# A change to a kernel

A Trainium2 kernel in Tile for eight cores. Each change is traced through the code before it is run; then its result is given, and at the end why.

## The inputs

From the reference program:

~~~python
kernel_name = 'mk_macaron_d1_jaxref_r4_3ccc56'
~~~

The reference program's inputs, by name, type and shape, before any split over the cores:

~~~text
L0_attn_x: bfloat16 [8, 512, 256]
L0_attn_wq_w: bfloat16 [256, 256]
L0_attn_wk_w: bfloat16 [256, 256]
L0_attn_wv_w: bfloat16 [256, 256]
L0_attn_q_norm_w: bfloat16 [256]
L0_attn_k_norm_w: bfloat16 [256]
L0_attn_alpha_w: bfloat16 [1, 16384]
L0_attn_theta_w: bfloat16 [1, 16384]
L0_attn_eta_w: bfloat16 [1, 16384]
L0_attn_mem_w0: bfloat16 [512, 256]
L0_attn_mem_w1: bfloat16 [256, 512]
L0_attn_mem_ln_w: bfloat16 [256]
L0_ffn_router_w: bfloat16 [256, 8]
L0_ffn_router_b: bfloat16 [8]
L0_ffn_sw1: bfloat16 [256, 512]
L0_ffn_sb1: bfloat16 [512]
L0_ffn_sw2: bfloat16 [512, 256]
L0_ffn_sb2: bfloat16 [256]
L0_ffn_rw1: bfloat16 [8, 256, 512]
L0_ffn_rb1: bfloat16 [8, 512]
L0_ffn_rw2: bfloat16 [8, 512, 256]
L0_ffn_rb2: bfloat16 [8, 256]
~~~

## The kernel

This version passes the check below. Parts that the changes do not touch are left out, as marked.

~~~python
from concourse import mybir
from concourse.masks import make_identity
BF = mybir.dt.bfloat16
F32 = mybir.dt.float32
I32 = mybir.dt.int32
ALU = mybir.AluOpType
ACT = mybir.ActivationFunctionType
AX = mybir.AxisListType.X
G8 = [list(range(8))]
AXES = ("core_a", "core_b", "hbm")
NCH = 8
MAGIC = 1585592812.0 + 30000.0
# ... lines 13 to 19 left out
def kernel(tc, ins, outs):
    nc = tc.nc
    out = outs[0]
    I = lambda n: ins["L0_" + n][:]
    V, S, P, T = nc.vector, nc.scalar, nc.gpsimd, nc.tensor
    with tc.sbuf_pool(name="const", bufs=1) as cp, tc.sbuf_pool(name="wk", bufs=1) as wk, \
            tc.sbuf_pool(name="wk2", bufs=2) as wk2, tc.sbuf_pool(name="sm", bufs=2) as sm, \
            tc.psum_pool(name="ps", bufs=1) as pp:
        UPT = ["hps", "ysum"]
        def ct(shape, dt, name):
# ... lines 30 to 69 stand in the diff
        V.memset(onesD[:], 1.0 / 256)
        onesf = ct([128, 128], F32, "onesf")
        V.memset(onesf[:], 1.0)
        ones1 = ct([1, 128], BF, "ones1")
        V.memset(ones1[:], 1.0)
# ... lines 75 to 78 left out
        mhalf = ct([128, 1], F32, "mhalf")
        V.memset(mhalf[:], -0.5)
        phalf = ct([128, 1], F32, "phalf")
        V.memset(phalf[:], 0.5)
        def rsq(dst, src, scale, eps, n):
# ... lines 84 to 167 stand in the diff
            mx = sm.tile([128, 8], F32, name="mx")
# ... lines 169 to 175 stand in the diff
            den = sm.tile([128, 8], F32, name="den")
            V.tensor_scalar(out=den[:], in0=th[:], scalar1=-1.0, scalar2=1.0, op0=ALU.mult, op1=ALU.add)
            V.reciprocal(den[:], den[:])
            ex = sm.tile([128, 8], F32, name="ex")
# ... lines 180 to 218 stand in the diff
        nrm_all = [ct([128, 8, 2], F32, f"nrm{t}") for t in range(NCH)]
        dln_all = [ct([128, 8, 2], F32, f"dln{t}") for t in range(NCH)]
        kk_all = [ct([128, 2048], BF, f"kka{t}") for t in range(NCH)]
        kT_all = [t_[:, 0:1024].rearrange("p (k R n) -> p k R n", k=2, R=8) for t_ in kk_all]
        ktm_all = [t_[:, 1024:2048].rearrange("p (b d) -> p b d", b=4) for t_ in kk_all]
# ... lines 224 to 229 left out
        fX = [kk_all[j][:].rearrange("p (R d) -> p R d", R=8) for j in range(4)]
        shared = [t_[:] for t_ in nrm_all + dln_all + kk_all + yr + dyT_all + dytm_all + sc_all + [fW0, fW1]]
        X1 = ct([128, 4, 256], F32, "X1")
        ktm = ct([128, 4, 256], BF, "ktm")
# ... lines 234 to 237 left out
        xn2Ts = ct([128, 4, 2, 128], BF, "xn2Ts")
        beta = ct([128, 8], F32, "beta")
        eta = ct([128, 8], F32, "eta")
        cth = ct([128, 8], F32, "cth")
        with tc.collective(replica_groups=G8, shared_outs=shared, sems=70) as cc:
            semi = [0]
            def bc(dst, src, acq, **kw):
                s_ = cc.sems[semi[0]]
                semi[0] += 1
                n = cc.remote_dma_broadcast_einops(dst, src, remote_sem=s_, **kw)
                cc.wait_inc(s_, n, acquire=[acq])
            def rms_a(nm, j, dn):
                ps = dn([128, 256], F32, "pj")
                for k in range(2):
                    T.matmul(ps[:], lhsT=xn2Ts[:, j, k, :], rhs=wT[nm][:, k, :], start=(k == 0), stop=(k == 1))
                th = wk.tile([128, 256], F32, name="pth")
                S.activation(th[:], ps[:], ACT.Tanh, scale=0.5)
                return ps, th
            def rms_b(ps, th):
                u = sm.tile([128, 256], F32, name="pu_")
                V.scalar_tensor_tensor(out=u[:], in0=th[:], scalar=1.0, in1=ps[:], op0=ALU.add, op1=ALU.mult)
                return u
            def rms_c(u):
                ms = sm.tile([128, 1], F32, name="ms")
                jk = wk.tile([128, 256], BF, name="junk")
                S.activation(jk[:], u[:], ACT.Square, accum_out=ms[:])
                return ms
            def rms_d(ms):
                r = sm.tile([128, 1], F32, name="pr")
                rsq(r[:], ms[:], 1.0 / 256, 4e-6, 1)
                return r
# ... lines 269 to 387 stand in the diff
            eh = 1e-6
            import struct
            bits = struct.unpack("<I", struct.pack("<f", eh))[0]
            hi_ = struct.unpack("<f", struct.pack("<I", bits & 0xFFFF0000))[0]
            V.memset(epsr[:], eh - hi_)
            V.memset(epsr[0:1], hi_)
            E = None
            Sx = lnS = None
            clip = None
            HAs = hps = None
            def b2_(a):
# ... lines 399 to 407 stand in the diff
                ct_ = cth[:, t:t + 1]
                last = t == NCH - 1
                kTt = kT_all[t]
                if t == 0:
                    hps = pp.tile([128, 512], F32, name="hps", tag="hps")
                    for h in range(2):
                        for k in range(2):
                            T.matmul(hps[64 * h:64 * h + 64, 0:256], lhsT=Wb[:, 64 * k:64 * k + 64], rhs=kTt[:, k, 4 * h:4 * h + 4, :].rearrange("p b n -> p (b n)"), start=(k == 0), stop=(k == 1))
                    Hc = hps[:, 0:256]
                else:
                    Hs = wk2.tile([128, 256], F32, name="Hs")
                    V.scalar_tensor_tensor(out=Hs[:], in0=hps[:, 256:512], scalar=clip[:], in1=HAs[:], op0=ALU.mult, op1=ALU.add)
                    Hc = Hs[:]
                    Wn = wk2.tile([128, 512], BF, name="Wb")
                    V.scalar_tensor_tensor(out=Wn[:, 256:512], in0=gp[:, 256:512], scalar=clip[:], in1=A[:, 256:512], op0=ALU.mult, op1=ALU.add)
                tT = wk2.tile([128, 256], F32, name="tT")
                S.activation(tT[:], Hc, ACT.Tanh, scale=0.5)
                uT = wk2.tile([128, 256], BF, name="uT")
                V.scalar_tensor_tensor(out=uT[:], in0=tT[:], scalar=1.0, in1=Hc, op0=ALU.add, op1=ALU.mult)
                W1T = Wb if t == 0 else Wn
                ysend = wk2.tile([128, 8, 2, 64], BF, name="ysend")
# ... lines 429 to 445 left out
                if t > 0:
# ... lines 447 to 454 left out
                    lnS, Wb, lnM = lnSn, Wn, lnN
# ... lines 456 to 471 left out
                V.tensor_tensor(out=L2[:], in0=cln[:], in1=lnM[:], op=ALU.mult)
                ncln = sm.tile([128, 2], F32, name="ncln")
                V.tensor_scalar(out=ncln[:], in0=cln[:], scalar1=-1.0, scalar2=None, op0=ALU.mult)
                LA = wk.tile([128, 2, 64], F32, name="LA")
                L2b = wk.tile([128, 2, 128], BF, name="L2b")
                cVK = wk.tile([128, 2, 64], F32, name="cVK")
                for k in range(2):
                    V.tensor_scalar(out=LA[:, k, :], in0=VK[:, t, k, :], scalar1=cln[:, k:k + 1], scalar2=None, op0=ALU.mult)
                    S.activation(L2b[:, k, :], onesD[:], ACT.Copy, scale=L2[:, k:k + 1])
                if t > 0:
                    S.activation(cG[:, 256:512], gp[:, 256:512], ACT.Copy, scale=clip[:])
                    Mn = wk2.tile([128, 512], F32, name="M")
                    P.tensor_tensor(out=Mn[:], in0=A[:], in1=cG[:], op=ALU.add)
                    if E is None:
                        Sn = cG
                    else:
                        Sn = wk2.tile([128, 512], F32, name="Sn")
                        P.tensor_tensor(out=Sn[:], in0=E[:], in1=cG[:], op=ALU.add)
                    Sx, M = Sn, Mn
                sg = wk2.tile([128, 256], F32, name="sg")
                V.tensor_scalar(out=sg[:], in0=t2[:], scalar1=0.5, scalar2=0.5, op0=ALU.mult, op1=ALU.add)
                htm = wk2.tile([128, 4, 2, 64], BF, name="htm")
# ... lines 494 to 500 stand in the diff
                yv = ysum[:, 0:128].rearrange("p (k n) -> p k n", k=2)
                y2 = wk.tile([128, 2, 64], BF, name="y2")
                S.activation(y2[:], yv, ACT.Square)
                lay = wk.tile([128, 2, 64], BF, name="lay")
                V.tensor_tensor(out=lay[:], in0=LA[:], in1=yv, op=ALU.mult)
                T.matmul(S1, lhsT=onesD[:], rhs=y2[:, 0, :], start=False, stop=False)
                T.matmul(S1, lhsT=onesD[:], rhs=y2[:, 1, :], start=False, stop=True)
                for k in range(2):
                    T.matmul(S2, lhsT=L2b[:, k, :], rhs=y2[:, k, :], start=(k == 0), stop=(k == 1))
                for k in range(2):
                    T.matmul(S3, lhsT=onesD[:], rhs=lay[:, k, :], start=(k == 0), stop=(k == 1))
                L2y = wk.tile([128, 2, 64], F32, name="L2y")
# ... lines 513 to 519 stand in the diff
                V.scalar_tensor_tensor(out=q2[:], in0=q1[:], scalar=-1.0 / (RC * RC), in1=S1, op0=ALU.mult, op1=ALU.mult)
                V.scalar_tensor_tensor(out=q3[:], in0=q2[:], scalar=RP, in1=q2[:], op0=ALU.add, op1=ALU.mult)
                V.scalar_tensor_tensor(out=r[:], in0=q3[:], scalar=RQ, in1=z0[:], op0=ALU.add, op1=ALU.mult)
                p_, r2, q_, r3, t_ = map(st64, ("p_", "r2", "q_", "r3", "t_"))
                u1 = wk.tile([128, 2, 64], F32, name="u1")
                u2 = wk.tile([128, 2, 64], F32, name="u2")
                V.tensor_tensor(out=p_[:], in0=r[:], in1=S2, op=ALU.mult)
                V.tensor_tensor(out=r2[:], in0=r[:], in1=r[:], op=ALU.mult)
                P.tensor_tensor(out=u2[:], in0=LA[:], in1=b2_(r[:]), op=ALU.mult)
                V.tensor_tensor(out=q_[:], in0=p_[:], in1=S3, op=ALU.subtract)
                V.tensor_tensor(out=r3[:], in0=r2[:], in1=r[:], op=ALU.mult)
                V.tensor_tensor(out=u1[:], in0=L2y[:], in1=b2_(r2[:]), op=ALU.mult)
                V.tensor_tensor(out=t_[:], in0=q_[:], in1=r3[:], op=ALU.mult)
                V.tensor_tensor(out=u1[:], in0=u2[:], in1=u1[:], op=ALU.subtract)
                v_ = wk.tile([128, 2, 64], F32, name="v_")
                V.tensor_tensor(out=v_[:], in0=b2_(t_[:]), in1=yv, op=ALU.mult)
                dyT = wk.tile([128, 2, 64], BF, name="dyT")
                V.tensor_tensor(out=dyT[:], in0=v_[:], in1=u1[:], op=ALU.add)
                dva, dma = dyT_all[t % 2], dytm_all[t % 2]
                bc(dva[:], dyT[:], dva[:], repeat="R p k f -> S p k R f")
                tpd = pp.tile([128, 512], BF, name="tpd", tag="misc")
                for k in range(2):
                    T.transpose(tpd[0:64, 128 * k:128 * k + 128], dyT[:, k, :], ident[:])
                dytm = wk.tile([64, 256], BF, name="dytm")
                S.copy(dytm[:], tpd[0:64, 0:256])
                bc(dma[:], dytm[:], dma[:], repeat="R (a b) f -> S (R a) b f", sizes=dict(b=4))
                a_ = wk2.tile([128, 4, 64], F32, name="a_")
                V.scalar_tensor_tensor(out=a_[:], in0=sgv, scalar=1.0, in1=htm[:, :, 0, :], op0=ALU.subtract, op1=ALU.mult)
                ds = wk2.tile([128, 4, 64], F32, name="ds")
                P.tensor_tensor(out=ds[:], in0=sgv, in1=a_[:], op=ALU.subtract)
                P.tensor_copy(htm[:, :, 1, :], htm[:, :, 0, :])
                A = wk2.tile([128, 512], F32, name="A")
                lnA = sm.tile([128, 2], F32, name="lnA")
                if t == 0:
                    E = lnE = None
                    S.activation(A[:], M[:], ACT.Copy, scale=be_)
                    V.tensor_scalar(out=lnA[:], in0=lnM[:], scalar1=be_, scalar2=None, op0=ALU.mult)
                else:
                    E = wk.tile([128, 512], F32, name="E")
                    lnE = sm.tile([128, 2], F32, name="lnE")
                    S.activation(E[:], Sx[:], ACT.Copy, scale=et_)
# ... lines 561 to 570 stand in the diff
                        for h in range(2):
                            for k in range(2):
                                T.matmul(hps[64 * h:64 * h + 64, c:c + 256], lhsT=src[:, 64 * k:64 * k + 64], rhs=kTn[:, k, 4 * h:4 * h + 4, :].rearrange("p b n -> p (b n)"), start=(k == 0), stop=(k == 1))
                    Ab = wk2.tile([128, 128], BF, name="Ab")
                    V.tensor_copy(Ab[:], A[:, 0:128])
                    hmm(Ab, 0)
                    HAs = wk2.tile([128, 256], F32, name="HAs")
                    S.copy(HAs[:], hps[:, 0:256])
                yh = wk.tile([128, 2, 64], F32, name="yh")
                V.tensor_tensor(out=yh[:], in0=b2_(r[:]), in1=yv, op=ALU.mult)
                dsend = sm.tile([128, 2], F32, name="dsend")
                e1 = wk.tile([128, 2, 64], F32, name="e1")
                for k in range(2):
                    V.scalar_tensor_tensor(out=e1[:, k, :], in0=yh[:, k, :], scalar=ncln[:, k:k + 1], in1=cVK[:, k, :], op0=ALU.mult, op1=ALU.add)
                for k in range(2):
                    e2 = wk.tile([128, 64], F32, name="e2")
                    V.scalar_tensor_tensor(out=e2[:], in0=e1[:, k, :], scalar=1.0, in1=yh[:, k, :], op0=ALU.mult, op1=ALU.mult, accum_out=dsend[:, k:k + 1])
                dhp = pp.tile([128, 2, 256], F32, name="dhp", tag="yp0")
                dh = dhp[:, 0, :].rearrange("p (b n) -> p b n", n=64)
                dv = dva[:].rearrange("p k R (a b) -> p k b (R a)", b=4)
                for b in range(4):
                    for k in range(2):
                        T.matmul(dh[:, b, :], lhsT=dv[:, k, b], rhs=Wb[:, 128 + 64 * k:192 + 64 * k], start=(k == 0), stop=(k == 1))
# ... lines 594 to 598 left out
                jk = wk2.tile([128, 256], BF, name="gjunk")
                for k in range(2):
                    for b in range(4):
                        T.matmul(gp[:, 128 + 64 * k:192 + 64 * k], lhsT=dma[:, b, 128 * k:128 * k + 128], rhs=htm[:, b, 0, :], start=(b == 0), stop=(b == 3))
                S.activation(jk[:, 128:256], gp[:, 128:256], ACT.Square, accum_out=nsend[:, 0:1])
                for k in range(2):
                    for b in range(4):
                        T.matmul(gp[:, 64 * k:64 * k + 64], lhsT=ktm_all[t][:, b, 128 * k:128 * k + 128], rhs=dH[:, b, :], start=(b == 0), stop=(b == 3))
                S.activation(jk[:, 0:128], gp[:, 0:128], ACT.Square, accum_out=nsend[:, 1:2])
                bc(nrm_all[t][:], nsend[:], nrm_all[t][:], repeat="R p f -> S p R f")
                if not last:
                    Gb = wk2.tile([128, 128], BF, name="Gb")
                    V.tensor_copy(Gb[:], gp[:, 0:128])
                red = sm.tile([128, 2], F32, name="red")
                V.reduce_sum(out=red[:], in_=dln_all[t][:].rearrange("p R c -> p c R"), axis=AX)
                dq = sm.tile([128, 1], F32, name="dq")
                dqj = sm.tile([128, 2], F32, name="dqj")
                V.scalar_tensor_tensor(out=dqj[:], in0=red[:], scalar=1.0, in1=red[:], op0=ALU.mult, op1=ALU.mult, accum_out=dq[:])
                if not last:
                    hmm(Gb, 256)
                tps = pp.tile([128, 32], F32, name="tps", tag="misc")
                T.matmul(tps[:, 16:17], lhsT=onesf[:], rhs=dq[:], start=True, stop=True)
# ... lines 621 to 635 stand in the diff
            V.scalar_tensor_tensor(out=lnN[:], in0=red[:], scalar=clip[:], in1=lnA[:], op0=ALU.mult, op1=ALU.add)
            Wb, lnM = Wn, lnN
            bc(fW0[:], Wb[:, 0:128].rearrange("p (k n) -> p k n", k=2), fW0[:], repeat="R p k f -> S p k R f")
            bc(fW1[:], Wb[0:64, 256:512], fW1[:], repeat="R (a b) f -> S (R a) b f", sizes=dict(b=4))
            lnd = wk.tile([128, 2, 128], F32, name="lnd")
            lnp = pp.tile([128, 512], F32, name="lnp", tag="misc")
            for k in range(2):
                V.tensor_scalar(out=lnd[:, k, :], in0=ident[:], scalar1=lnM[:, k:k + 1], scalar2=None, op0=ALU.mult)
                T.matmul(lnp[:, 128 * k:128 * k + 128], lhsT=onesf[:], rhs=lnd[:, k, :], start=True, stop=True)
# ... lines 645 to 674 stand in the diff
~~~

## The check

Each version is built for the chip and then run in the instruction-level simulator with its race detector on. The run must end, and the outputs must be finite and agree with the reference within bounds. A version can fail by a data race, a semaphore race, a deadlock, NaN or inf, wrong values, a read of memory that it has not written, or a refusal by the build. The simulator fills memory that was never written with NaN and refuses most reads of bytes that still belong to an earlier tile. Tile gives a tile its slot at its first write; tiles of one tag take their slots in the order in which the code first writes them, while other ready work may be reordered; a deadlock over slots is found when the kernel is built.

## Change 1, to the kernel above

~~~diff
--- before.py
+++ after.py
@@ -30,40 +30,48 @@
             return cp.tile(shape, dt, name=name)
         X0 = ct([128, 4, 256], BF, "X0")
         nc.sync.dma_start(out=X0[:], in_=I("attn_x")[0].rearrange("(j p) d -> p j d", p=128))
+        warm = ct([128, 1], F32, "warm")
+        V.memset(warm[:], 0.0)
+        S.activation(warm[:], warm[:], ACT.Gelu)
         rw = ct([128, 2, 8], BF, "rw")
         nc.sync.dma_start(out=rw[:], in_=I("ffn_router_w").rearrange("(k p) e -> p k e", p=128))
         rbr = ct([1, 8], BF, "rbr")
         nc.sync.dma_start(out=rbr[:], in_=I("ffn_router_b").unsqueeze(0))
         b1raw = ct([36, 128], BF, "b1raw")
+        b2 = ct([9, 256], BF, "b2")
         nc.sync.dma_start(out=b1raw[0:32], in_=I("ffn_rb1").rearrange("e (m p) -> (e m) p", p=128))
-        nc.sync.dma_start(out=b1raw[32:36], in_=I("ffn_sb1").rearrange("(m p) -> m p", p=128))
-        b2 = ct([9, 256], BF, "b2")
-        nc.sync.dma_start(out=b2[0:8], in_=I("ffn_rb2"))
-        nc.sync.dma_start(out=b2[8:9], in_=I("ffn_sb2").unsqueeze(0))
+        nc.scalar.dma_start(out=b1raw[32:36], in_=I("ffn_sb1").rearrange("(m p) -> m p", p=128))
+        nc.scalar.dma_start(out=b2[0:8], in_=I("ffn_rb2"))
+        nc.scalar.dma_start(out=b2[8:9], in_=I("ffn_sb2").unsqueeze(0))
         w1 = [ct([128, 2, 512], BF, f"w1_{e}") for e in range(9)]
         w2 = [ct([128, 4, 256], BF, f"w2_{e}") for e in range(9)]
+        wraw = {nm: ct([128, 2, 256], BF, f"w{nm}raw") for nm in ("q", "k", "v")}
+        m0raw = ct([64, 256], BF, "m0raw")
+        m1raw = ct([128, 2, 64], BF, "m1raw")
+        aw = ct([128, 3, 256], BF, "aw")
+        nraw = ct([1, 2, 256], BF, "nraw")
+        lnraw = ct([2, 128], BF, "lnraw")
+        def load_w(nm):
+            nc.sync.dma_start(out=wraw[nm][:], in_=I(f"attn_w{nm}_w").rearrange("(k p) h -> p k h", p=128))
         for e in range(9):
             s1 = I("ffn_rw1")[e] if e < 8 else I("ffn_sw1")
             s2 = I("ffn_rw2")[e] if e < 8 else I("ffn_sw2")
             nc.sync.dma_start(out=w1[e][:], in_=s1.rearrange("(k p) h -> p k h", p=128))
             nc.sync.dma_start(out=w2[e][:], in_=s2.rearrange("(k p) h -> p k h", p=128))
-        wraw = {}
-        for nm in ("q", "k", "v"):
-            wraw[nm] = ct([128, 2, 256], BF, f"w{nm}raw")
-            nc.sync.dma_start(out=wraw[nm][:], in_=I(f"attn_w{nm}_w").rearrange("(k p) h -> p k h", p=128))
-        m0raw = ct([64, 256], BF, "m0raw")
-        nc.sync.dma_start(out=m0raw[:], in_=I("attn_mem_w0"))
-        m1raw = ct([128, 2, 64], BF, "m1raw")
-        nc.sync.dma_start(out=m1raw[:], in_=I("attn_mem_w1").rearrange("(k p) h -> p k h", p=128))
-        aw = ct([128, 3, 256], BF, "aw")
-        for i, nm in enumerate(("alpha", "eta", "theta")):
-            for h in range(2):
-                nc.sync.dma_start(out=aw[64 * h:64 * h + 64, i, :], in_=I(f"attn_{nm}_w")[0].rearrange("(n d) -> n d", d=256))
-        nraw = ct([1, 2, 256], BF, "nraw")
-        nc.sync.dma_start(out=nraw[:, 0, :], in_=I("attn_q_norm_w").unsqueeze(0))
-        nc.sync.dma_start(out=nraw[:, 1, :], in_=I("attn_k_norm_w").unsqueeze(0))
-        lnraw = ct([2, 128], BF, "lnraw")
-        nc.sync.dma_start(out=lnraw[:], in_=I("attn_mem_ln_w").rearrange("(k p) -> k p", p=128))
+            if e == 1:
+                for i, nm in enumerate(("alpha", "eta", "theta")):
+                    for h in range(2):
+                        nc.scalar.dma_start(out=aw[64 * h:64 * h + 64, i, :], in_=I(f"attn_{nm}_w")[0].rearrange("(n d) -> n d", d=256))
+                nc.scalar.dma_start(out=nraw[:, 0, :], in_=I("attn_q_norm_w").unsqueeze(0))
+                nc.scalar.dma_start(out=nraw[:, 1, :], in_=I("attn_k_norm_w").unsqueeze(0))
+                nc.scalar.dma_start(out=lnraw[:], in_=I("attn_mem_ln_w").rearrange("(k p) -> k p", p=128))
+            if e == 4:
+                load_w("k")
+                load_w("v")
+            if e == 6:
+                nc.sync.dma_start(out=m0raw[:], in_=I("attn_mem_w0"))
+                nc.sync.dma_start(out=m1raw[:], in_=I("attn_mem_w1").rearrange("(k p) h -> p k h", p=128))
+        load_w("q")
         ident = ct([128, 128], BF, "ident")
         make_identity(nc, ident[:])
         onesD = ct([128, 128], BF, "onesD")
@@ -84,84 +92,82 @@
             tmp = sm.tile([128, n], F32, name=f"rsq{n}")
             V.tensor_scalar(out=tmp[:], in0=src, scalar1=scale, scalar2=eps, op0=ALU.mult, op1=ALU.add)
             P.tensor_tensor(out=dst, in0=tmp[:], in1=mhalf[:].broadcast_to((128, n)), op=ALU.pow)
-        def tp(dst, src, k, m, eng):
-            t_ = pp.tile([128, 512], BF, name="tpp", tag=UPT[eng])
+        class Cyc:
+            def __init__(self, tags):
+                self.tags, self.i = tags, 0
+            def __call__(self, shape, dt, name):
+                self.i += 1
+                return pp.tile(shape, dt, name=name, tag=self.tags[self.i % len(self.tags)])
+        pro_up, pro_dn = Cyc(["bu0", "bu1", "hps", "ysum"]), Cyc(["bd", "yp0", "yp1", "misc"])
+        def tp(dst, src, k, m, q=pro_dn):
+            t_ = q([128, 512], BF, "tpp")
             T.transpose(t_[0:m, 0:k], src, ident[0:k, 0:k])
-            (S.copy if eng else V.tensor_copy)(dst, t_[0:m, 0:k])
+            V.tensor_copy(dst, t_[0:m, 0:k])
         b1 = ct([128, 36], F32, "b1")
-        tp(b1[:], b1raw[:], 36, 128, 0)
-        wT = {}
-        for nm in ("q", "k", "v"):
-            wT[nm] = ct([128, 2, 256], BF, f"w{nm}T")
-            for a in range(2):
-                for b in range(2):
-                    tp(wT[nm][:, a, 128 * b:128 * b + 128], wraw[nm][:, b, 128 * a:128 * a + 128], 128, 128, b)
+        wT = {nm: ct([128, 2, 256], BF, f"w{nm}T") for nm in ("q", "k", "v")}
         lnM = ct([128, 2], F32, "lnM0")
-        tp(lnM[:], lnraw[:], 2, 128, 0)
         nbc = ct([128, 2, 256], F32, "nbc")
-        nps = pp.tile([128, 512], F32, name="nps", tag=UPT[0])
-        T.matmul(nps[:], lhsT=ones1[:], rhs=nraw[:].rearrange("o a d -> o (a d)"), start=True, stop=True)
-        V.tensor_copy(nbc[:].rearrange("p a d -> p (a d)"), nps[:])
         Wb = wk2.tile([128, 512], BF, name="Wb")
         M = wk2.tile([128, 512], F32, name="M")
-        for k in range(2):
-            tp(Wb[:, 64 * k:64 * k + 64], m0raw[:, 128 * k:128 * k + 128], 64, 128, 0)
-            dupw = sm.tile([128, 2, 64], BF, name="dupw")
-            V.tensor_copy(dupw[:], m1raw[:, k, :].unsqueeze(1).broadcast_to((128, 2, 64)))
-            tp(Wb[:, 256 + 128 * k:384 + 128 * k], dupw[:].rearrange("p a b -> p (a b)"), 128, 128, 1)
-        V.tensor_copy(Wb[:, 128:256], m1raw[:].rearrange("p a b -> p (a b)"))
-        V.tensor_copy(M[:], Wb[:])
-        def layernorm(X, split, res):
+        def prep_w(nm):
+            for a in range(2):
+                t_ = pro_dn([128, 256], BF, "tpp")
+                for b in range(2):
+                    T.transpose(t_[:, 128 * b:128 * b + 128], wraw[nm][:, b, 128 * a:128 * a + 128], ident[:])
+                V.tensor_copy(wT[nm][:, a, :], t_[:])
+        def prep_misc():
+            tp(lnM[:], lnraw[:], 2, 128)
+            nps = pro_dn([128, 512], F32, "nps")
+            T.matmul(nps[:], lhsT=ones1[:], rhs=nraw[:].rearrange("o a d -> o (a d)"), start=True, stop=True)
+            V.tensor_copy(nbc[:].rearrange("p a d -> p (a d)"), nps[:])
+        def prep_mem():
+            for k in range(2):
+                tp(Wb[:, 64 * k:64 * k + 64], m0raw[:, 128 * k:128 * k + 128], 64, 128)
+                dupw = sm.tile([128, 2, 64], BF, name="dupw")
+                P.tensor_copy(dupw[:], m1raw[:, k, :].unsqueeze(1).broadcast_to((128, 2, 64)))
+                tp(Wb[:, 256 + 128 * k:384 + 128 * k], dupw[:].rearrange("p a b -> p (a b)"), 128, 128)
+            P.tensor_copy(Wb[:, 128:256], m1raw[:].rearrange("p a b -> p (a b)"))
+            P.tensor_copy(M[:], Wb[:])
+        xTs = ct([128, 4, 2, 128], BF, "xTs")
+        wE = [ct([128, 9], F32, f"wE{j}") for j in range(4)]
+        def ln_a(X):
             st = sm.tile([128, 6], F32, name="st")
             V.bn_stats(out=st[:], in_=X)
             mv = sm.tile([128, 2], F32, name="mv")
             V.bn_aggr(out=mv[:], in_=st[:])
             rstd = sm.tile([128, 1], F32, name="rstd")
             rsq(rstd[:], mv[:, 1:2], 1.0, 1e-5, 1)
-            yield
+            return mv, rstd
+        def ln_b(X, mv, rstd):
             nmr = sm.tile([128, 1], F32, name="nmr")
             V.scalar_tensor_tensor(out=nmr[:], in0=mv[:, 0:1], scalar=-1.0, in1=rstd[:], op0=ALU.mult, op1=ALU.mult)
             hi = sm.tile([128, 256], BF, name="hi")
             V.tensor_scalar(out=hi[:], in0=X, scalar1=rstd[:], scalar2=nmr[:], op0=ALU.mult, op1=ALU.add)
-            res.append(hi)
-            if split:
-                xf = wk.tile([128, 256], F32, name="xf")
-                P.tensor_scalar(out=xf[:], in0=X, scalar1=rstd[:], scalar2=nmr[:], op0=ALU.mult, op1=ALU.add)
-                lo = sm.tile([128, 256], BF, name="lo")
-                P.tensor_tensor(out=lo[:], in0=xf[:], in1=hi[:], op=ALU.subtract)
-                res.append(lo)
-            yield
-        class Cyc:
-            def __init__(self, tags):
-                self.tags, self.i = tags, 0
-            def __call__(self, shape, dt, name):
-                self.i += 1
-                return pp.tile(shape, dt, name=name, tag=self.tags[self.i % len(self.tags)])
-        def ffn_block(X, acc, fin, up, dn):
-            res = []
-            yield from layernorm(X, True, res)
-            hi, lo = res
+            return nmr, hi
+        def pre(j, X, acc, up, dn):
+            mv, rstd = ln_a(X)
+            yield
+            nmr, hi = ln_b(X, mv, rstd)
+            xf = wk.tile([128, 256], F32, name="xf")
+            P.tensor_scalar(out=xf[:], in0=X, scalar1=rstd[:], scalar2=nmr[:], op0=ALU.mult, op1=ALU.add)
+            lo = wk.tile([128, 256], BF, name="lo")
+            P.tensor_tensor(out=lo[:], in0=xf[:], in1=hi[:], op=ALU.subtract)
+            yield
             tp_ = up([128, 4, 128], BF, "tpx")
             for k in range(2):
                 T.transpose(tp_[:, k, :], hi[:, 128 * k:128 * k + 128], ident[:])
+            for k in range(2):
                 T.transpose(tp_[:, 2 + k, :], lo[:, 128 * k:128 * k + 128], ident[:])
-            xT = wk2.tile([128, 4, 128], BF, name="xT")
-            S.copy(xT[:], tp_[:])
-            yield 'P'
+            S.copy(xTs[:, j], tp_[:, 0:2])
+            xl = wk.tile([128, 2, 128], BF, name="xl")
+            V.tensor_copy(xl[:], tp_[:, 2:4])
+            yield
             lgp = dn([128, 8], F32, "lgp")
-            for k in range(4):
-                T.matmul(lgp[:], lhsT=xT[:, k, :], rhs=rw[:, k % 2, :], start=(k == 0), stop=False)
+            for k in range(2):
+                T.matmul(lgp[:], lhsT=xTs[:, j, k, :], rhs=rw[:, k, :], start=(k == 0), stop=False)
+            for k in range(2):
+                T.matmul(lgp[:], lhsT=xl[:, k, :], rhs=rw[:, k, :], start=False, stop=False)
             T.matmul(lgp[:], lhsT=ones1[:], rhs=rbr[:], start=False, stop=True)
-            def upmm(e):
-                u_ = up([128, 4, 128], F32, "up")
-                for m in range(4):
-                    for k in range(2):
-                        T.matmul(u_[:, m, :], lhsT=w1[e][:, k, 128 * m:128 * m + 128], rhs=xT[:, k, :], start=(k == 0), stop=(k == 1))
-                h1 = wk2.tile([128, 4, 128], BF, name="h1", tag="h1")
-                for m in range(4):
-                    S.activation(h1[:, m, :], u_[:, m, :], ACT.Gelu, bias=b1[:, 4 * e + m:4 * e + m + 1])
-                return h1
-            h1 = upmm(0)
             yield
             lg = sm.tile([128, 8], F32, name="lg")
             V.tensor_copy(lg[:], lgp[:])
@@ -169,7 +175,7 @@
             V.max(out=mx[:], in_=lg[:])
             d = sm.tile([128, 8], F32, name="d")
             V.tensor_scalar(out=d[:], in0=lg[:], scalar1=mx[:, 0:1], scalar2=None, op0=ALU.subtract)
-            yield 'P'
+            yield
             th = sm.tile([128, 8], F32, name="th")
             S.activation(th[:], d[:], ACT.Tanh, scale=0.5)
             yield
@@ -180,39 +186,49 @@
             V.scalar_tensor_tensor(out=ex[:], in0=th[:], scalar=1.0, in1=den[:], op0=ALU.add, op1=ALU.mult)
             sme = sm.tile([128, 1], F32, name="sme")
             V.reduce_sum(out=sme[:], in_=ex[:], axis=AX)
-            yield
             V.tensor_scalar(out=sme[:], in0=sme[:], scalar1=2.0, scalar2=None, op0=ALU.mult)
             V.reciprocal(sme[:], sme[:])
             V.scalar_tensor_tensor(out=ex[:], in0=lg[:], scalar=mx[:, 1:2], in1=ex[:], op0=ALU.is_ge, op1=ALU.mult)
-            w = sm.tile([128, 9], F32, name="w")
+            w = wE[j]
             V.memset(w[:, 8:9], 0.5)
             V.tensor_scalar(out=w[:, 0:8], in0=ex[:], scalar1=sme[:], scalar2=None, op0=ALU.mult)
             wb = sm.tile([128, 9], BF, name="wb")
             V.tensor_copy(wb[:], w[:])
-            yield 'P'
+            yield
             wTp = dn([128, 128], BF, "wTp")
             T.transpose(wTp[0:9, :], wb[:], ident[:])
-            yield
             wTs = sm.tile([9, 128], BF, name="wTs")
             V.tensor_copy(wTs[:], wTp[0:9, :])
-            yield 'P'
+            yield
             bp = dn([128, 256], F32, "bp")
             T.matmul(bp[:], lhsT=wTs[:], rhs=b2[:], start=True, stop=True)
-            prev = None
-            for e in range(10):
-                yield
-                if e == 0:
-                    V.tensor_tensor(out=acc, in0=bp[:], in1=X, op=ALU.add)
-                else:
-                    V.scalar_tensor_tensor(out=(fin if e == 9 else acc), in0=d_[:], scalar=w[:, e - 1:e], in1=acc, op0=ALU.mult, op1=ALU.add)
-                if e < 9:
-                    yield 'P'
-                    hn = upmm(e + 1) if e < 8 else None
-                    d_ = dn([128, 256], F32, "dn")
-                    for m in range(4):
-                        T.matmul(d_[:], lhsT=h1[:, m, :], rhs=w2[e][:, m, :], start=(m == 0), stop=(m == 3))
-                    h1 = hn
-            yield
+            V.tensor_tensor(out=acc, in0=bp[:], in1=X, op=ALU.add)
+            yield
+        def up_u(j, e, up, tag):
+            u_ = up([128, 4, 128], F32, "up")
+            for m in range(4):
+                for k in range(2):
+                    T.matmul(u_[:, m, :], lhsT=w1[e][:, k, 128 * m:128 * m + 128], rhs=xTs[:, j, k, :], start=(k == 0), stop=(k == 1))
+            h1 = wk2.tile([128, 4, 128], BF, name="h1", tag=tag)
+            for m in range(4):
+                S.activation(h1[:, m, :], u_[:, m, :], ACT.Gelu, bias=b1[:, 4 * e + m:4 * e + m + 1])
+            return h1
+        def dn_u(e, h1, dn):
+            d_ = dn([128, 256], F32, "dn")
+            for m in range(4):
+                T.matmul(d_[:], lhsT=h1[:, m, :], rhs=w2[e][:, m, :], start=(m == 0), stop=(m == 3))
+            return d_
+        def acc_u(j, e, d_, acc, fin):
+            V.scalar_tensor_tensor(out=(fin if e == 8 else acc), in0=d_[:], scalar=wE[j][:, e:e + 1], in1=acc, op0=ALU.mult, op1=ALU.add)
+        def experts(j, acc, fin, up, dn, tag="h1"):
+            h1 = up_u(j, 0, up, tag)
+            for e in range(9):
+                yield "P"
+                hn = up_u(j, e + 1, up, tag) if e < 8 else None
+                d_ = dn_u(e, h1, dn)
+                h1 = hn
+                yield "D"
+                acc_u(j, e, d_, acc, fin)
         def run(g):
             for _ in g:
                 pass
@@ -269,119 +285,190 @@
             def rms_e(widx, r, u, dst):
                 V.scalar_tensor_tensor(out=dst, in0=u[:], scalar=r[:], in1=nbc[:, widx, :], op0=ALU.mult, op1=ALU.mult)
             def kv_block(j, up, dn):
-                res = []
-                yield from layernorm(X1[:, j, :], False, res)
-                hi = res[0]
+                X = X1[:, j, :]
+                mv, rstd = ln_a(X)
+                yield "XD"
+                nmr, hi = ln_b(X, mv, rstd)
+                yield "P"
                 tp_ = up([128, 2, 128], BF, "tpx2")
                 for k in range(2):
                     T.transpose(tp_[:, k, :], hi[:, 128 * k:128 * k + 128], ident[:])
                 S.copy(xn2Ts[:, j], tp_[:])
+                yield "D"
                 dots = sm.tile([128, 3], F32, name="dots")
                 for i in range(3):
                     junk = sm.tile([128, 256], BF, name="junk2")
                     V.scalar_tensor_tensor(out=junk[:], in0=hi[:], scalar=1.0, in1=aw[:, i, :], op0=ALU.mult, op1=ALU.mult, accum_out=dots[:, i:i + 1])
-                yield 'P'
+                yield "P"
                 ps, th = rms_a("k", j, dn)
-                yield
+                yield "XD"
                 u = rms_b(ps, th)
+                yield "P"
+                ms = rms_c(u)
                 dps = dn([128, 2, 3], F32, "dps")
                 for h in range(2):
                     T.matmul(dps[:, h, :], lhsT=hm[:, h, :], rhs=dots[:], start=True, stop=True)
-                yield
-                ms = rms_c(u)
+                ps = up([128, 2, 128], F32, "pv")
+                for k in range(2):
+                    for kk in range(2):
+                        T.matmul(ps[:, k, :], lhsT=wT["v"][:, kk, 128 * k:128 * k + 128], rhs=xn2Ts[:, j, kk, :], start=(kk == 0), stop=(kk == 1))
+                th = wk.tile([128, 2, 128], F32, name="vth")
+                S.activation(th[:], ps[:], ACT.Tanh, scale=0.5)
+                yield "XD"
+                r = rms_d(ms)
                 sc = sm.tile([128, 2, 3], F32, name="sc")
                 V.tensor_copy(sc[:], dps[:])
                 scs = sm.tile([128, 2, 2], F32, name="scs")
                 V.tensor_copy(scs[:], sc[:, :, 0:2])
-                yield
                 bc(sc_all[j][:], scs[:].rearrange("p h i -> p (h i)"), sc_all[j][:], repeat="R p f -> S p R f")
-                r = rms_d(ms)
-                pss = []
-                ps = up([128, 2, 128], F32, "pv")
-                for k in range(2):
-                    for kk in range(2):
-                        T.matmul(ps[:, k, :], lhsT=wT["v"][:, kk, 128 * k:128 * k + 128], rhs=xn2Ts[:, j, kk, :], start=(kk == 0), stop=(kk == 1))
-                th = sm.tile([128, 2, 128], F32, name="vth")
-                S.activation(th[:], ps[:], ACT.Tanh, scale=0.5)
-                yield
+                vv = wk.tile([128, 2, 128], F32, name="vv")
+                V.scalar_tensor_tensor(out=vv[:], in0=th[:], scalar=1.0, in1=ps[:], op0=ALU.add, op1=ALU.mult)
+                yield "XD"
                 rms_e(1, r, u, ktm[:, j, :])
-                vv = sm.tile([128, 2, 128], F32, name="vv")
-                V.scalar_tensor_tensor(out=vv[:], in0=th[:], scalar=1.0, in1=ps[:], op0=ALU.add, op1=ALU.mult)
-                yield 'P'
+                for h in range(2):
+                    t = 2 * j + h
+                    bc(ktm_all[t], ktm[64 * h:64 * h + 64, j, :], ktm_all[t], repeat="R (a b) f -> S (R a) b f", sizes=dict(b=4))
+                yield "P"
                 t_ = up([128, 2, 128], BF, "tpk")
                 for k in range(2):
                     T.transpose(t_[:, k, :], ktm[:, j, 128 * k:128 * k + 128], ident[:])
                 S.copy(kTo[:, 2 * j:2 * j + 2].rearrange("p c k n -> p k c n"), t_[:].rearrange("p k (c n) -> p k c n", n=64))
-                yield
+                yield "XD"
                 for h in range(2):
                     t = 2 * j + h
                     bc(kT_all[t], kTo[:, t], kT_all[t], repeat="R p k f -> S p k R f")
-                    bc(ktm_all[t], ktm[64 * h:64 * h + 64, j, :], ktm_all[t], repeat="R (a b) f -> S (R a) b f", sizes=dict(b=4))
                 for k in range(2):
                     V.scalar_tensor_tensor(out=VK[:, 2 * j:2 * j + 2, k, :], in0=vv[:, k, :].rearrange("p (c n) -> p c n", n=64), scalar=0.5, in1=kTo[:, 2 * j:2 * j + 2, k, :], op0=ALU.mult, op1=ALU.subtract)
                 be = sm.tile([128, 4], F32, name="be")
                 V.reduce_sum(out=be[:], in_=sc_all[j][:].rearrange("p R c -> p c R"), axis=AX)
-                yield 'P'
+                yield "P"
                 tht = sm.tile([128, 4], F32, name="tht")
                 S.activation(tht[:], be[:], ACT.Tanh, scale=0.5 / 8)
                 tht2 = sm.tile([128, 2], F32, name="tht2")
                 S.activation(tht2[:], sc[:, :, 2], ACT.Tanh, scale=0.5)
-                yield
+                yield "XD"
                 tv = tht[:].rearrange("p (h i) -> p i h", i=2)
                 V.tensor_scalar(out=beta[:, 2 * j:2 * j + 2], in0=tv[:, 0], scalar1=-0.5, scalar2=0.5, op0=ALU.mult, op1=ALU.add)
                 V.tensor_scalar(out=eta[:, 2 * j:2 * j + 2], in0=tv[:, 1], scalar1=0.5, scalar2=0.5, op0=ALU.mult, op1=ALU.add)
                 c0 = 0.5 * 0.01 * 2.0 / 131072.0
                 V.tensor_scalar(out=cth[:, 2 * j:2 * j + 2], in0=tht2[:], scalar1=c0, scalar2=c0, op0=ALU.mult, op1=ALU.add)
-                yield
             def q_block(j, up, dn):
                 ps, th = rms_a("q", j, dn)
-                yield
+                yield "XD"
                 u = rms_b(ps, th)
-                yield
+                yield "P"
                 ms = rms_c(u)
-                yield
+                yield "XD"
                 r = rms_d(ms)
-                yield
+                yield "XD"
                 rms_e(0, r, u, qtm[:, j, :])
                 qb = sm.tile([128, 256], BF, name="qb")
                 V.tensor_copy(qb[:], qtm[:, j, :])
                 P.tensor_tensor(out=qtm[:, j, :], in0=qtm[:, j, :], in1=X1[:, j, :], op=ALU.add)
-                yield 'P'
+                yield "P"
                 t_ = up([128, 2, 128], BF, "tpq")
                 for k in range(2):
                     T.transpose(t_[:, k, :], qb[:, 128 * k:128 * k + 128], ident[:])
                 S.copy(qT[:, j], t_[:])
-                yield
-            pro_up, pro_dn = Cyc(["bu0", "bu1", "hps", "ysum"]), Cyc(["bd", "yp0", "misc"])
-            run(ffn_block(X0[:, 0, :], X1[:, 0, :], X1[:, 0, :], pro_up, pro_dn))
-            run(kv_block(0, pro_up, pro_dn))
+            class Thread:
+                def __init__(self, gens):
+                    self.gens, self.i, self.kind = gens, 0, None
+                    self.win = -1
+                    self.fresh()
+                def fresh(self):
+                    if self.i < len(self.gens):
+                        self.g, self.kind, self.need = self.gens[self.i]
+                    else:
+                        self.g, self.kind, self.need = None, None, None
+                def ready(self, cls=None):
+                    if self.g is None or (self.need is not None and not done[self.need]):
+                        return False
+                    if "X" in self.kind and self.win == cur[0]:
+                        return False
+                    return cls is None or cls in self.kind
+                def step(self):
+                    self.win = cur[0]
+                    try:
+                        self.kind = next(self.g)
+                        self.need = None
+                    except StopIteration:
+                        done[self.i_name()] = True
+                        self.i += 1
+                        self.fresh()
+                def i_name(self):
+                    return self.names[self.i]
+            done = {}
+            cur = [0]
+            def window():
+                cur[0] += 1
+            def thread(items):
+                for n, _, _, _ in items:
+                    done.setdefault(n, False)
+                th_ = Thread.__new__(Thread)
+                th_.names = [n for n, _, _, _ in items]
+                Thread.__init__(th_, [(g, k, need) for _, g, k, need in items])
+                return th_
+            def pump(th_, cls=None, n=1):
+                for _ in range(n):
+                    if not th_.ready(cls):
+                        return
+                    th_.step()
+            def finish(name, *ths):
+                while not done[name]:
+                    window()
+                    for th_ in ths:
+                        if not done[name]:
+                            pump(th_)
             bg_up, bg_dn = Cyc(["bu0", "bu1"]), Cyc(["bd"])
-            def bg_all():
-                for j in range(1, 4):
-                    yield from ffn_block(X0[:, j, :], X1[:, j, :], X1[:, j, :], bg_up, bg_dn)
-                    yield from kv_block(j, bg_up, bg_dn)
-                    yield "mark%d" % j
-                for j in range(4):
-                    yield "P"
-                    yield from q_block(j, bg_up, bg_dn)
-            bgen = bg_all()
-            marks = set()
-            nxt = ["D"]
-            def pump(n, cls=None):
-                for _ in range(n):
-                    if cls and nxt[0] != cls:
-                        return
+            def blk(j):
+                return X1[:, j, :]
+            man = tc.manual_schedule()
+            man.__enter__()
+            pres = [pre(j, X0[:, j, :], blk(j), pro_up, pro_dn) for j in range(4)]
+            tp(b1[:], b1raw[:], 36, 128)
+            for _ in range(3):
+                next(pres[0])
+            next(pres[1])
+            run(pres[0])
+            def chain(gs):
+                for g in gs:
+                    yield from g
+            plist = chain(pres[1:])
+            E0 = experts(0, blk(0), blk(0), pro_up, pro_dn, "h1")
+            E1 = experts(1, blk(1), blk(1), pro_up, pro_dn, "h1b")
+            next(E0)
+            for e in range(9):
+                for _ in range(2):
                     try:
-                        m_ = next(bgen)
+                        next(E0)
                     except StopIteration:
-                        return
-                    if m_ and m_.startswith("mark"):
-                        marks.add(m_)
-                        m_ = None
-                    nxt[0] = m_ or "D"
-            def pump_until(mark):
-                while mark not in marks:
-                    pump(1)
+                        pass
+                for _ in range(4):
+                    next(plist, None)
+                if e == 2:
+                    next(E1)
+                if e > 2:
+                    next(E1)
+                    next(E1)
+                if e == 3:
+                    prep_misc()
+                if e == 6:
+                    prep_w("k")
+                if e == 7:
+                    prep_w("v")
+                if e == 8:
+                    prep_mem()
+            K0 = kv_block(0, pro_up, pro_dn)
+            for _ in K0:
+                next(E1, None)
+            run(E1)
+            run(plist)
+            prep_w("q")
+            Et = thread([("f2", experts(2, blk(2), blk(2), bg_up, bg_dn), "P", None), ("f3", experts(3, blk(3), blk(3), bg_up, bg_dn), "P", None)])
+            Kt = thread([("k1", kv_block(1, bg_up, bg_dn), "D", None), ("q0", q_block(0, bg_up, bg_dn), "P", None),
+                         ("k2", kv_block(2, bg_up, bg_dn), "D", "f2"), ("q1", q_block(1, bg_up, bg_dn), "P", None),
+                         ("q2", q_block(2, bg_up, bg_dn), "P", None), ("k3", kv_block(3, bg_up, bg_dn), "D", "f3"),
+                         ("q3", q_block(3, bg_up, bg_dn), "P", None)])
             epsr = ct([2, 64], BF, "epsr")
             ones2b = ct([2, 128], BF, "ones2b")
             V.memset(ones2b[:], 1.0)
@@ -399,9 +486,6 @@
                 return a.unsqueeze(1).broadcast_to((128, 2, 64))
             def st64(n):
                 return wk.tile([128, 64], F32, name=n)
-            NP = [5, 2, 4, 2]
-            man = tc.manual_schedule()
-            man.__enter__()
             for t in range(NCH):
                 be_ = beta[:, t:t + 1]
                 et_ = eta[:, t:t + 1]
@@ -494,7 +578,11 @@
                 sgv = sg[:].rearrange("p (b n) -> p b n", n=64)
                 Hpv = Hsb[:].rearrange("p (b n) -> p b n", n=64)
                 V.tensor_tensor(out=htm[:, :, 0, :], in0=sgv, in1=Hpv, op=ALU.mult)
-                pump(NP[0])
+                window()
+                pump(Et, "D")
+                pump(Et, "P")
+                pump(Kt, None, 2)
+                pump(Et, "D")
                 ysum = pp.tile([128, 512], F32, name="ysum", tag="ysum")
                 for r_ in range(8):
                     T.matmul(ysum[:, 0:128], lhsT=ident[:], rhs=yr[t % 2][:, r_, :], start=(r_ == 0), stop=(r_ == 7))
@@ -513,7 +601,9 @@
                 for k in range(2):
                     S.activation(L2y[:, k, :], yv[:, k, :], ACT.Copy, scale=L2[:, k:k + 1])
                 S.activation(cVK[:], VK[:, t], ACT.Copy, scale=ct_)
-                pump(NP[1], "P")
+                window()
+                pump(Et, "P")
+                pump(Kt, "P")
                 z0, q1, q2, q3, r = map(st64, ("z0", "q1", "q2", "q3", "r"))
                 V.tensor_scalar(out=z0[:].bitcast(I32), in0=S1.bitcast(I32), scalar1=-0.5, scalar2=MAGIC, op0=ALU.mult, op1=ALU.add)
                 V.tensor_tensor(out=q1[:], in0=z0[:], in1=z0[:], op=ALU.mult)
@@ -561,10 +651,13 @@
                     V.tensor_scalar(out=lnE[:], in0=lnS[:], scalar1=et_, scalar2=None, op0=ALU.mult)
                     V.scalar_tensor_tensor(out=A[:], in0=M[:], scalar=be_, in1=E[:], op0=ALU.mult, op1=ALU.add)
                     V.scalar_tensor_tensor(out=lnA[:], in0=lnM[:], scalar=be_, in1=lnE[:], op0=ALU.mult, op1=ALU.add)
-                pump(NP[2])
+                window()
+                pump(Et, "D")
+                pump(Et, "P")
+                pump(Kt, None, 2)
                 if not last:
                     if t % 2 == 1:
-                        pump_until("mark%d" % (t // 2 + 1))
+                        finish("k%d" % (t // 2 + 1), Kt, Et)
                     kTn = kT_all[t + 1]
                     hps = pp.tile([128, 512], F32, name="hps", tag="hps")
                     def hmm(src, c):
@@ -621,15 +714,17 @@
                 T.matmul(tps[:, 0:16], lhsT=onesf[:], rhs=nrm_all[t][:].rearrange("p R c -> p (R c)"), start=True, stop=True)
                 for b in range(4):
                     T.matmul(gp[:, 256:512], lhsT=htm[:, b].rearrange("p a n -> p (a n)"), rhs=dma[:, b, :], start=(b == 0), stop=(b == 3))
+                window()
+                pump(Et, "D")
+                pump(Et, "P")
+                pump(Kt, "P")
                 tot = sm.tile([128, 1], F32, name="tot")
                 V.reduce_sum(out=tot[:], in_=tps[:, 0:17], axis=AX)
                 P.tensor_tensor(out=tot[:], in0=tot[:], in1=phalf[:], op=ALU.pow)
                 V.tensor_scalar(out=tot[:], in0=tot[:], scalar1=1e-6, scalar2=1.0, op0=ALU.add, op1=ALU.max)
                 clip = sm.tile([128, 1], F32, name="clip")
                 V.reciprocal(clip[:], tot[:])
-                pump(NP[3], 'P')
-            pump(1000)
-            man.__exit__(None, None, None)
+            finish("q3", Kt, Et)
             Wn = wk2.tile([128, 512], BF, name="Wb")
             V.scalar_tensor_tensor(out=Wn[:], in0=gp[:], scalar=clip[:], in1=A[:], op0=ALU.mult, op1=ALU.add)
             lnN = sm.tile([128, 2], F32, name="lnN")
@@ -645,30 +740,44 @@
             lnb = wk.tile([128, 256], F32, name="lnb")
             V.tensor_copy(lnb[:], lnp[:, 0:256])
             w0v = fW0[:].rearrange("p k R (a b) -> p k b (R a)", b=4)
-            t_up, t_dn = Cyc(["bu0", "bu1", "hps", "ysum"]), Cyc(["bd", "yp0", "yp1", "misc"])
+            t_up, t_dn = Cyc(["bu0", "bu1", "hps"]), Cyc(["bd", "yp0", "yp1"])
+            r_ps = Cyc(["misc", "ysum"])
             X2 = qtm
-            for j in range(4):
-                hp = t_up([128, 4, 128], F32, "hq")
+            def read(j):
+                hp = r_ps([128, 4, 128], F32, "hq")
                 for b in range(4):
                     for k in range(2):
                         T.matmul(hp[:, b, :], lhsT=w0v[:, k, b], rhs=qT[:, j, k, :], start=(k == 0), stop=(k == 1))
                 th = wk2.tile([128, 4, 128], F32, name="qth")
                 S.activation(th[:], hp[:], ACT.Tanh, scale=0.5)
+                yield
                 uq = wk2.tile([128, 4, 128], BF, name="uq")
                 V.scalar_tensor_tensor(out=uq[:], in0=th[:], scalar=1.0, in1=hp[:], op0=ALU.add, op1=ALU.mult)
-                yq = t_dn([128, 256], F32, "yq")
+                yq = r_ps([128, 256], F32, "yq")
                 for b in range(4):
                     T.matmul(yq[:], lhsT=uq[:, b, :], rhs=fW1[:, b, :], start=(b == 0), stop=(b == 3))
-                ysb = wk.tile([128, 256], F32, name="ysb")
-                V.tensor_tensor(out=ysb[:], in0=yq[:], in1=lnb[:], op=ALU.mult)
+                yield
                 jk = wk.tile([128, 256], BF, name="junk")
                 ms = sm.tile([128, 1], F32, name="ms")
                 S.activation(jk[:], yq[:], ACT.Square, accum_out=ms[:])
-                rq = sm.tile([128, 1], F32, name="pr")
-                rsq(rq[:], ms[:], 1.0 / 256, 4e-6, 1)
+                ysb = wk.tile([128, 256], F32, name="ysb")
+                V.tensor_tensor(out=ysb[:], in0=yq[:], in1=lnb[:], op=ALU.mult)
+                yield
+                rq = rms_d(ms)
+                yield
                 V.scalar_tensor_tensor(out=X2[:, j, :], in0=ysb[:], scalar=rq[:], in1=qtm[:, j, :], op0=ALU.mult, op1=ALU.add)
+                yield
+                yield from pre(j, X2[:, j, :], blk(j), r_ps, r_ps)
+            rd = [read(j) for j in range(4)]
+            run(rd[0])
             for j in range(4):
                 xo = sm.tile([128, 256], BF, name="xo")
-                run(ffn_block(X2[:, j, :], X1[:, j, :], xo[:], t_up, t_dn))
+                for i, _ in enumerate(experts(j, blk(j), xo[:], t_up, t_dn)):
+                    if j < 3 and i % 2:
+                        next(rd[j + 1], None)
+                        next(rd[j + 1], None)
+                if j < 3:
+                    run(rd[j + 1])
                 bc(fX[j], xo[:], fX[j], repeat="R p f -> S p R f")
                 nc.sync.dma_start(out=out[:, 128 * j:128 * j + 128, :].rearrange("R p d -> p R d"), in_=fX[j])
+            man.__exit__(None, None, None)
~~~

### Trace

1. The diff, in order.
 - Setup: `warm` is added, some loads move to `nc.scalar.dma_start`, the loads are reordered, and `wraw`, `aw` and others are declared earlier.
 - Prologue: `tp` takes a `Cyc` over PSUM tags (`pro_up` bu0, bu1, hps, ysum; `pro_dn` bd, yp0, yp1, misc). `prep_w`, `prep_misc` and `prep_mem` become functions.
 - `ffn_block` is split into `pre` and `experts`, with new tiles `xTs`, `wE`, `lo`, `xl` and tag `h1b`.
 - `kv_block` and `q_block` get yields labelled "XD", "P", "D".
 - `Thread`, `window`, `pump` and `finish` replace `bgen`. Two threads, `Et` and `Kt`, share `bg_up` (bu0, bu1) and `bg_dn` (bd).
 - `manual_schedule` opens before the prologue and closes after the tail.
 - Main loop: four pump groups per t.
 - Tail: `read(j)` generators on `r_ps` (misc, ysum), with experts on `t_up` and `t_dn`.

2. Setup. `S.activation(warm[:], warm[:], ACT.Gelu)` reads bytes that the line above it memsets. The Trainium skill allows plain DMAs from ScalarE's queue as well as SyncE's. All nine `w1`/`w2` and all three `wraw` are still loaded: `load_w("k")` and `load_w("v")` at e == 4, and `load_w("q")` after the loop. Nothing is lost.

3. Prologue preparation. Does each consumer find its bytes? `prep_w` transposes `wraw[nm][:, b, 128*a...]` into columns 128b and copies to `wT[nm][:, a, :]`, the old layout. `prep_misc` (e == 3) precedes `rms_e` in `K0`, `prep_w("k")`/`("v")` come at e == 6 and 7, and "q" comes before `q0`. The Pool copies in `prep_mem` touch only SBUF. Closed by those call positions.

4. Prologue interleave. `pre` has nine yields. `pres[0]` runs to its end before `E0`. `pres[1]` stands at yield 1; e = 0 takes it to 5 and e = 1 to 9, so `acc` for block 1 is written before the first `next(E1)` at e = 2. Block 2 stops at yield 4 (`lgp` written) when e = 2 ends; at e = 3 one dn tile is allocated before `V.tensor_copy(lg[:], lgp[:])`. `pro_dn` has four tags, so `lgp` is read before its bank comes round. Block 3 ends at e = 6. In `K0`, `ps` and `pv` each cross one `E1` step, still fewer than four allocations.

5. Background threads. Pool `pp` has `bufs=1`, and `bg_dn = Cyc(["bd"])` has one tag, so bd is one slot for every `dn` tile of both threads. In `experts`, `d_` is written in the "P" step and read by `acc_u` in the next, "D", step. In `kv_block`, `ps` from `rms_a` is written in a "P" step and read by `rms_b` one step later, labelled "XD". Can a second bd tile be first written while the first still has a read to come?

6. Run t = 0.
 - Group 1: `Et` is "P", does `up_u(2, 0)` and stays "P". `Kt` does `ln_a`, becoming "XD" in this window, so its second pump returns.
 - Group 2: `Et` P does up 1 and d_0, becoming "D". `Kt` is not "P".
 - Group 3: `Et` D acc 0; P up 2, d_1; `Kt` does `ln_b` ("P"), then `tpx2` ("D"); `Et` D acc 1. No `finish`, because t is even.
 - Group 4: `Et` P up 3, d_2, becoming "D"; `Kt` is "D", so `pump(Kt, "P")` does nothing.

7. Run t = 1, group 1. `pump(Et, "D")` does acc 2. `pump(Et, "P")` does up 4 and d_3 in bd. `pump(Kt, None, 2)` does the dots, becoming "P", and then `rms_a("k", 1)`: `ps = dn([128, 256], F32, "pj")` takes bd. `Kt` becomes "XD". The last `pump(Et, "D")` does acc 3. The `ps` matmul on TensorE must wait for acc 3 on VectorE, which comes after it in the text. VectorE's work before acc 3 does not need `ps`, so by engine order this crossing can resolve.

8. Group 2 of t = 1: `pump(Et, "P")`. `Et` is "P" after acc 3, so it does up 5 and then `d_ = dn(...)`, bd again. The previous bd tile is `ps`, whose reader `V.scalar_tensor_tensor(out=u[:], in0=th[:], scalar=1.0, in1=ps[:], ...)` in `rms_b` has not been issued. `pump(Kt, "P")` cannot issue it, since "P" is not in "XD". So d_4's first matmul must wait for `rms_b`.

9. Group 3 of t = 1. The first call is `pump(Et, "D")`: acc 4 on VectorE, reading d_4. Only afterwards does `pump(Kt, None, 2)` issue `rms_b`, also on VectorE. Under `tc.manual_schedule()`, still open here, acc 4 precedes `rms_b` on VectorE, whose queue the Trainium skill gives as strict FIFO. Acc 4 waits for d_4, d_4 for the release of `ps`, that release for `rms_b`, and `rms_b` stands behind acc 4. That is a closed cycle.

10. Does another path open it? First writes within a tag keep code order, so d_4 cannot take bd before `ps`. A second cycle covers the same span: VectorE's `A` at t = 1 reads `E`; `E` is on ScalarE behind `S.copy(dytm[:], tpd[0:64, 0:256])`; that needs the TensorE transpose queued behind d_4, whose matmuls the Trainium skill keeps in program order. `rms_b` follows `A` on VectorE. No later line, not even `finish("k1", Kt, Et)` further on in the same t, moves `rms_b` earlier.

11. Tail. `read(j)` alternates misc and ysum; `hp` is fully read by `uq` before the third allocation, and `yq` before the fourth. `experts(j)` gives 18 yields and 18 nexts for `rd[j+1]`, which needs 14. X1 block j+1 is rewritten by its own `pre` before `experts(j+1)`. No fault.

12. Weighing. The prologue and tail changes hold. The bd slot shared by `Et` and `Kt` makes a cycle at t = 1 that is fixed by the written order and independent of data. It is found when slots are resolved at the build, before any value is computed. The one doubt is how far manual scheduling lets VectorE depart from the written order. The forecast is a deadlock.

Verdict before the run: it deadlocks (chance of passing: 7 in 100).

### Result

The version deadlocked.

~~~text
concourse.bass_interp.DeadlockException: Deadlock detected!
Tile dn_1417 (needed by I-1418, InstMatmult from kernel.py::219) is waiting for a slot of tag 'bd' of pool 'ps' (bufs=1); all of that tag's slots are held by pj_1374.
If the tiles on a line above must be live at the same time, raise bufs= for their tag or give some of them another tag.
Core 0, ins I-1419, InstMatmult from kernel.py::219 deadlocked waiting for instruction I-1418, InstMatmult from kernel.py::219 to start in instruction I-1419
Core 0, ins I-1420, InstMatmult from kernel.py::219 deadlocked waiting for instruction I-1419, InstMatmult from kernel.py::219 to start in instruction I-1420
Core 0, ins I-1454, InstMatmult from kernel.py::632 deadlocked waiting for instruction I-1421, InstMatmult from kernel.py::219 to start in instruction I-1454
Core 0, ins I-1455, InstMatmult from kernel.py::632 deadlocked waiting for instruction I-1454, InstMatmult from kernel.py::632 to start in instruction I-1455
Core 0, ins I-1457, InstTensorCopy from kernel.py::634 deadlocked waiting for instruction I-1454, InstMatmult from kernel.py::632 to complete in instruction I-1457
Core 0, ins I-1457, InstTensorCopy from kernel.py::634 deadlocked waiting for instruction I-1455, InstMatmult from kernel.py::632 to complete in instruction I-1457
Core 0, ins I-1458, InstRemoteDMABroadcastHostgenTriggerAnt from kernel.py::263 deadlocked waiting for instruction I-1457, InstTensorCopy from kernel.py::634 to complete in instruction I-1458
Core 0, ins I-1459, InstRemoteWaitInc from kernel.py::264 deadlocked waiting for instruction I-1458, InstRemoteDMABroadcastHostgenTriggerAnt from kernel.py::263 to complete in instruction I-1459
Core 0, ins I-1463, InstTensorTensor from kernels/tile_own_cb820f91b
~~~

## Trying a fix

Steps 8 and 9 found this: `dn_1417` is d_4, first written by I-1418 at line 219, and `pj_1374` is the `ps` from `rms_a` holding `bd`. The message is cut at I-1463. A repair must issue `rms_b` before d_4.

~~~diff
--- before.py
+++ after.py
@@ -375,4 +375,5 @@
                     self.gens, self.i, self.kind = gens, 0, None
                     self.win = -1
+                    self.hold = False
                     self.fresh()
                 def fresh(self):
@@ -389,4 +390,5 @@
                 def step(self):
                     self.win = cur[0]
+                    n0 = bg_dn.i
                     try:
                         self.kind = next(self.g)
@@ -396,4 +398,5 @@
                         self.i += 1
                         self.fresh()
+                    self.hold = bg_dn.i != n0
                 def i_name(self):
                     return self.names[self.i]
@@ -413,4 +416,10 @@
                     if not th_.ready(cls):
                         return
+                    if "P" in th_.kind:
+                        for o in (Et, Kt):
+                            if o is not th_ and o.hold:
+                                if not o.ready():
+                                    return
+                                o.step()
                     th_.step()
             def finish(name, *ths):
~~~

A step that takes `bd` leaves `hold` set; the other thread's "P" step now first issues the holder's next step, which makes the last read, or stands back. This covers `pj`, `dps` and `dn`, and `pv` beside `dps`. `finish` still progresses, because each holder is ready in a new window. No tile is added. The remaining risk is a fault in the tail or in left-out lines that the deadlock hid, which lowers the chance only moderately. Chance of passing: 84 in 100.

The patched version passed the check.

The run confirms that the `bd` cycle is gone and no second fault shows under the check; the patched version was not run on a chip. It cures the fault and keeps both threads. "A repair must issue `rms_b` before d_4" is too strong: `rms_b` could also be issued just after d_4, ahead of `A`, acc 4 and all else that waits for d_4. Acc 3 stands in that place behind `ps` in step 7, and the message shows that `pj_1374` did get the slot. A further tag is no easy way out, since the eight PSUM tags printed already take one bank each of the eight. The gate covers every "P" step, even `tpk`, which takes no `bd`, and can pull an acc step into groups 2 and 4, giving up some spacing.

## Why change 1 failed

The rule that decides the case is that a tag with one slot serves its tiles in the order of their first writes, and the next tile waits for the last use of the one before. The order of first writes comes from the check's description. Before the change, a single generator `bgen` ran all background work in sequence, so each `bd` tile had its reader issued before the next one was allocated.

On a chip. The build stops while the instructions are being ordered, so no program exists and nothing reaches a chip.

The trace in hindsight. Steps 7 to 9 decided it. The message names the pair of tiles they predict, which settles the doubt left in step 12 about manual scheduling. Step 10's second path is the one the printed lines begin to show.

Step 1 lists `lo` among "new tiles"; the removed `layernorm` already had `lo = sm.tile(...)`, and the change moves it to `wk`. Step 6 puts acc 1 at the end of group 3 of t = 0, but only group 1 ends with a second `pump(Et, "D")`; acc 1 is issued by the first call of group 4, which still leaves both threads in the state that step 7 starts from. Step 4 is also wrong that `pv` crosses an `E1` step: `E1` has taken 13 steps before `K0`, issues its last `d_` at the fifth yield of `K0` and ends at the sixth, and `pv` is written before the seventh, so only `ps` crosses one. None of these slips bears on the verdict.

Recounted and holding: nine yields in `pre`, 18 against 14 in the tail. The patched version keeps the prologue and tail as the change wrote them and passes, in line with steps 3, 4 and 11 finding no fault there.

To carry over. When generators pumped in separate steps under `tc.manual_schedule()` share a one-slot tag, list the allocations and last reads in the order the pumps issue them; a tile whose reader is issued after another thread's next allocation of that tag, behind work on its engine that needs that allocation, closes a cycle.
